# A change to a kernel

A Trainium2 kernel in raw Bass. Each change is traced through the code before it is run; then its result is given, and at the end why.

## The kernel

This version passes the check below. Parts that the changes do not touch are left out, as marked.

~~~python
from contextlib import ExitStack
import concourse.bass as bass
from concourse import mybir
F32 = mybir.dt.float32
BF16 = mybir.dt.bfloat16
ALU = mybir.AluOpType
ACT = mybir.ActivationFunctionType
AX = mybir.AxisListType
# ... lines 9 to 14 stand in the diff
    F0 = dram["L0_ffn_w1"].shape[2]
# ... lines 16 to 22 left out
    SCALE = float(DH) ** -0.5
# ... lines 24 to 35 stand in the diff
            return ctx.enter_context(nc.sbuf_tensor(name, shape, dt))
        def sem(name):
            return ctx.enter_context(nc.semaphore(name))
# ... lines 39 to 62 left out
        ident = sb("ident", [P, P])
# ... lines 64 to 69 left out
        sel_c = sb("sel_c", [P, 2, P], BF16)
        rev = sb("rev", [P, NT, E])
        power = sb("power", [P, 2, NT * E])
        rel_stack = sb("rel_stack", [P, 2 * T], BF16)
# ... lines 74 to 81 stand in the diff
        tmp = sb("tmp", [P, NT, D])
        xn_t = sb("xn_t", [P, T])
        h_t = sb("h_t", [P, T])
        c_t = sb("c_t", [LAT, T])
# ... lines 86 to 91 stand in the diff
        o_t["rel"] = o_t["mla"]
# ... lines 93 to 95 left out
        rstd = sb("rstd", [P, NT])
# ... lines 97 to 111 stand in the diff
        crow = sb("crow", [P, P], BF16)
        crow_mid = sb("crow_mid", [2, P])
        hid_a = probs[:, 0:3 * T].rearrange("p (n t) -> p n t", n=3)
        hid_b = probs[:, 3 * T:6 * T].rearrange("p (n t) -> p n t", n=3)
        hid_c = probs[:, 6 * T:9 * T].rearrange("p (n t) -> p n t", n=3)
# ... lines 117 to 123 stand in the diff
        s_load = sem("weights_loaded")
# ... lines 125 to 131 left out
        s_pow = sem("powers_done")
        s_gs = sem("power_inputs_ready")
# ... lines 134 to 138 left out
        s_proj = {a: sem("qk_projected_" + a) for a in ATT}
        s_vproj = {a: sem("v_projected_" + a) for a in ATT}
        s_lat = sem("latent_projected")
        s_ct = sem("c_t_copied")
        s_qkf = {a: sem("qk_copied_" + a) for a in ATT}
# ... lines 144 to 155 stand in the diff
        s_or = {a: sem("o_raw_copied_" + a) for a in ATT}
        s_ort = {a: sem("o_raw_transposed_" + a) for a in ATT}
        s_on = {a: sem("o_normalised_" + a) for a in ATT}
        s_ot = {a: sem("o_transposed_" + a) for a in ATT}
        s_otc = {a: sem("o_t_copied_" + a) for a in ATT}
# ... lines 161 to 171 left out
        s_wp = {0: sem("combine_split_0"), 1: sem("combine_split_1")}
# ... lines 173 to 181 left out
        s_dist = sem("squared_distance")
# ... lines 183 to 189 stand in the diff
        s_rc = sem("rel_max_over_keys")
        s_rct = sem("rel_max_row_transposed")
        s_rcs = sem("rel_max_split")
        s_rsh = sem("rel_scores_shifted")
        s_link2 = sem("rel_vector_chain")
# ... lines 195 to 211 left out
            loads.append((wd[:, e, :, :], dram["L1_ffn_W2"][e].rearrange("(c p) d -> p c d", p=CW)))
# ... lines 213 to 218 stand in the diff
            tail = NREL - 256
            relx = probs[0:DH, 0:1024]
            sp.dma_start(relx[:, 0:256], rel_t[:, tail:NREL]).then_inc(s_relx, 16)
            sp.dma_start(relx[:, 256:256 + NREL], rel_t).then_inc(s_relx, 16)
            with nc.allow_non_contiguous_dma(reason="one row repeated, and short biases"):
                for dst, src in bias_loads:
                    sp.dma_start(dst.rearrange("p e c -> p (e c)"), src).then_inc(s_load, 16)
                for dst, src in loads:
                    sp.dma_start(dst, src).then_inc(s_load, 16)
# ... lines 228 to 233 left out
            sp.wait_ge(s_rel_sp, 48)
            for n in range(2):
                for s, p in enumerate((0, 1, 2, 0, 1, 0)):
                    sp.dma_start(rel_stack[64 * n + DH * s:64 * n + DH * s + DH, n:2 * T],
                                 rel_d[p][:, 0:2 * T - n]).then_inc(s_rel_ld, 16)
            sp.wait_ge(s_load, NLOAD)
            sp.wait_ge(s_vset, 3)
            sp.wait_ge(s_out, 16)
            with sp.Fori(0, B) as i:
# ... lines 243 to 282 stand in the diff
        @block.gpsimd
        def _(pool):
            made = [0]
            def done(ins):
                made[0] += 1
                ins.then_inc(s_const, 1)
# ... lines 289 to 313 left out
            for n in range(2):
                keep(sel_c[:], ALU.not_equal, 1.0, -32 * n, [[-1, 2], [0, P]], 1)
                after()
# ... lines 317 to 328 stand in the diff
                return nc.scalar.activation(out, in_, ACT.Identity, bias=bias, scale=scale)
            act.wait_ge(s_load, NLOAD)
            act.wait_ge(s_vset, 3)
            with act.Fori(0, B) as i:
                def copy_qk(a, qbank, kbank, bq, bks):
                    if a != "win":
                        act.wait_ge(s_parts[{"mla": "win", "rel": "mla"}[a]], i * 2 + 2)
                    act.wait_ge(s_proj[a], i * 2 + 1)
# ... lines 337 to 342 stand in the diff
                ident_of(h_t[:], PS[:, 1, :], scale=col["L0_ffn_g1"][:, 0:1]).then_inc(s_xnt, 1)
                act.wait_ge(s_lat, i + 1)
# ... lines 345 to 350 stand in the diff
                    act.wait_ge(s_st["win"], i * (H // 2) + n + 1)
# ... lines 352 to 354 left out
                    nc.scalar.activation(p2[:, :, 0:3 * WQ], PS[:, b:b + 2, 0:3 * WQ], ACT.Exp)
                    nc.scalar.activation(p2[:, :, 3 * WQ:3 * WQ + P],
# ... lines 357 to 362 stand in the diff
                    act.wait_ge(s_st["mla"], i * H + h + 1)
                    b = 3 * (h % 2)
                    o = (h // 4) % 2 * 5120 + (h % 4) * 1280
                    nc.scalar.activation(probs[:, o:o + 1280],
                                         PS[:, b:b + 3, :].rearrange("p b c -> p (b c)")[:, 0:1280],
                                         ACT.Exp).then_inc(s_ex["mla"], 1)
# ... lines 369 to 373 left out
                nc.scalar.activation(tc[:, 5], tc[:, 4], ACT.Exp).then_inc(s_ge[0], 1)
# ... lines 375 to 381 left out
                ident_of(y_t, PS[:, 6, :], bias=col["L0_attn_bo"][:, 0:1]).then_inc(s_yc[0], 1)
# ... lines 383 to 399 stand in the diff
                    if n >= 3:
                        act.wait_ge(s_hu, i * N1 + n - 2)
                    nc.scalar.activation(hid_a[0:CW, n % 3], PS[0:CW, 2 * (n % 2), :], ACT.Silu,
# ... lines 403 to 409 stand in the diff
            cnt = [0]
            def link0(ins):
                cnt[0] += 1
                ins.then_inc(s_link0, 1)
# ... lines 414 to 417 left out
            v.memset(k_stack[0:96], 0.0)
            v.memset(k_stack[96:P], 1.0)
# ... lines 420 to 425 stand in the diff
            v.memset(vm[:, :, :, DH:DH + 1], 1.0)
# ... lines 427 to 446 left out
            with dve.Fori(0, B) as i:
                def link(ins):
                    cnt[0] += 1
                    ins.then_inc(s_link, 1)
                    dve.wait_ge(s_link, i * NLINK + cnt[0])
                def norm(src, dst, n, eps, rms, out_sem, out_value):
# ... lines 453 to 463 left out
                    else:
                        v.tensor_scalar_add(rvar[:], mv[:, :, 1], eps).then_inc(s_gs, 1)
                    dve.wait_ge(s_pow, i * 5 + n + 1)
                    for j in range(NT):
                        if rms:
                            last = v.tensor_scalar_mul(dst[:, j], src[:, j], rstd[:, j:j + 1])
                        else:
                            last = v.tensor_scalar(dst[:, j], src[:, j], mv[:, j, 0:1], rstd[:, j:j + 1],
                                                   ALU.subtract, ALU.mult)
                    last.then_inc(out_sem, 1)
# ... lines 474 to 484 stand in the diff
                    link(v.tensor_tensor(k_f[:], k_f[:], k_parts[:, 0], ALU.subtract))
                    v.tensor_copy(qd[1], q)
                    link(v.tensor_copy(k_parts[:, 1], k_f[:]))
                    v.tensor_tensor(qd[2], q, qd[1], ALU.subtract).then_inc(s_parts[a], 1)
                    v.tensor_tensor(k_parts[:, 2], k_f[:], k_parts[:, 1], ALU.subtract).then_inc(s_parts[a], 1)
                def copy_v(a, dst, bank, bias):
                    dve.wait_ge(s_vproj[a], i + 1)
                    out = dst[:, :, :, 0:DH]
                    src = PS[:, bank, :].rearrange("p (j h d) -> p j h d", j=NT, h=H)
                    if bias is None:
                        v.tensor_copy(out, src).then_inc(s_v[a], 1)
                    else:
                        for j in range(NT):
# ... lines 498 to 510 stand in the diff
                        v.tensor_copy(o_raw[:, g, :], PS[:, 6 + g % 2, :]).then_inc(s_or[a], 1)
                def normalise(a):
                    dve.wait_ge(s_ort[a], i + 1)
                    src = PS[:, 0:4, :].rearrange("p j (h c) -> p j h c", h=H)
# ... lines 515 to 545 left out
                def split_combine(k, bank):
                    dve.wait_ge(s_cbt[k], i + 1)
                    src = PS[0:E, bank, :]
# ... lines 549 to 554 left out
                    v.tensor_copy(wparts[64:64 + E], wt_f).then_inc(s_wp[k], 1)
# ... lines 556 to 559 left out
# ... lines 560 to 574 stand in the diff
                    b = 2 * (n % 3)
# ... lines 576 to 584 stand in the diff
                link(v.tensor_tensor(xn[:].rearrange("p j d -> p (j d)"), PS[:, 6, :],
# ... lines 586 to 617 left out
                v.tensor_scalar_max(top[:, 7], top[:, 7], 1e-12).then_inc(s_gs, 1)
# ... lines 619 to 659 stand in the diff
# ... lines 660 to 676 left out
        def _(pe):
            mm = nc.tensor.matmul
# ... lines 679 to 681 left out
            with pe.Fori(0, B) as i:
# ... lines 683 to 686 left out
                def by_token(bank, x_t, w, n):
# ... lines 688 to 696 stand in the diff
# ... lines 697 to 707 left out
                mm(PS[:, 3, :], W["L0_attn_Wk"][:], xn_t[:], start=True, stop=True).then_inc(s_proj["win"], 1)
                by_token(4, xn_t, W["L0_attn_Wv"][:], D).then_inc(s_vproj["win"], 1)
                pe.wait_ge(s_xnt, i * 3 + 2)
                mm(PS[:, 5, :], W["L0_ffn_Wq"][:], h_t[:], start=True, stop=True).then_inc(s_proj["mla"], 1)
                mm(PS[0:LAT, 6, :], wdkv[:], h_t[:], start=True, stop=True).then_inc(s_lat, 1)
                pe.wait_ge(s_ct, i + 1)
                mm(PS[:, 7, :], wuk[:], c_t[:], start=True, stop=True).then_inc(s_proj["mla"], 1)
                by_token(0, c_t, wuv[:], D).then_inc(s_vproj["mla"], 1)
# ... lines 716 to 740 stand in the diff
                        h = 2 * n + r
                        for kt in range(NT):
# ... lines 743 to 745 left out
                            mm(out, k_stack[:, h, kt * P:kt * P + P], q_stack[:, h, kt * P:kt * P + w],
                               start=first, stop=True, skip_group_check=True)
# ... lines 748 to 753 stand in the diff
                    p4 = probs[:, g % 2 * 5120:g % 2 * 5120 + 2560].rearrange("p (r c) -> p r c", r=4)
# ... lines 755 to 761 stand in the diff
                    last.then_inc(s_pv["win"], 1)
# ... lines 763 to 766 left out
# ... lines 767 to 773 stand in the diff
                    keys = P * (j + 1)
                    if n >= 3:
                        pe.wait_ge(s_mx["mla"], i * len(MLA_MAX) + n - 2)
                    for r in range(nh):
                        h = h0 + r
                        c = (r % per) * keys
                        mm(PS[:, b + r // per, c:c + keys], q_stack[:, h, j * P:j * P + P], k_stack[:, h, 0:keys],
                           start=(r % per == 0), stop=True, skip_group_check=True)
# ... lines 782 to 791 stand in the diff
                        w = T - kt * P
                        mm(PS[:, b + bank, c:c + w], k_stack[:, h, kt * P:kt * P + P], q_stack[:, h, kt * P:T],
                           start=first, stop=True, skip_group_check=True)
                        last = mm(PS[:, b + bank, c:c + P], identb[:], causal_kq[:], start=False, stop=True,
# ... lines 796 to 801 stand in the diff
                    p4 = probs[:, g % 2 * 5120:g % 2 * 5120 + 5120].rearrange("p (r c) -> p r c", r=4)
# ... lines 803 to 809 stand in the diff
                for h in range(H):
# ... lines 811 to 814 left out
                pe.wait_ge(s_or["mla"], i * 4 + 4)
# ... lines 816 to 859 left out
                mm(PS[:, 1, :], W["L1_attn_Wq"][:], xn_t[:], start=True, stop=True).then_inc(s_proj["rel"], 1)
                mm(PS[:, 2, :], W["L1_attn_Wk"][:], xn_t[:], start=True, stop=True).then_inc(s_proj["rel"], 1)
                by_token(3, xn_t, W["L1_attn_Wv"][:], D).then_inc(s_vproj["rel"], 1)
                by_token(4, xn_t, cen_t[:], E).then_inc(s_dist, 1)
                pe.wait_ge(s_cb[1], i + 1)
# ... lines 865 to 930 stand in the diff
# ... lines 931 to 936 left out
                pe.wait_ge(s_otc["rel"], i + 1)
# ... lines 938 to 978 left out
~~~

## The check

Each version is built for the chip and then run in the instruction-level simulator with its race detector on. The run must end, and the outputs must be finite and agree with the reference within bounds. A version can fail by a data race, a semaphore race, a deadlock, NaN or inf, wrong values, a read of memory that it has not written, or a refusal by the build. The simulator fills memory that was never written with NaN and refuses most reads of bytes that still belong to an earlier tile.

## Change 1, to the kernel above

~~~diff
--- before.py
+++ after.py
@@ -9,6 +9,8 @@
 def two_layers(nc, dram):
     B, T, D = dram["L0_attn_x"].shape
     H, DH = 16, 8
+    HT = H // 2
+    LB = 32
     P = 128
     NT = T // P
     E = dram["L0_ffn_gate_w"].shape[1]
@@ -24,12 +26,14 @@
     LOW = -1e30
     NREL = dram["L1_attn_rel_emb"].shape[0]
     QP = 3 * T + 1
+    VW = 16
     SHIFT = 112
-    HT = H // 2
-    LB = 32
     NCONST = 28
-    MLA_MAX = [(j, h0, n, n // 2) for j, n in ((0, 8), (1, 4), (2, 2), (3, 2)) for h0 in range(0, H, n)]
-    NS = 8
+    MLA_MAX = [(j, h0, n, n // 2) for half in (0, HT) for j, n in ((0, 8), (1, 4), (2, 2), (3, 2))
+               for h0 in range(half, half + HT, n)]
+    WIN_MAX = [(j, h0) for half in (0, HT) for j in range(NT) for h0 in range(half, half + HT, 4)]
+    NS = NT * (P // LB) * 2
+    NSQ = NS // NT
     ctx = ExitStack()
     with ctx:
         def sb(name, shape, dt=F32):
@@ -74,8 +78,8 @@
         q_stack = sb("q_stack", [P, H, T], BF16)
         k_stack = sb("k_stack", [P, H, T], BF16)
         probs = sb("probs", [P, 2 * 4 * 1280])
-        v0 = sb("v0", [P, NT, H, 32])
-        vm = sb("vm", [P, NT, H, 32])
+        v0 = sb("v0", [P, NT, H, VW])
+        vm = sb("vm", [P, NT, H, VW])
         x = sb("x", [P, NT, D])
         xn = sb("xn", [P, NT, D])
         x1 = sb("x1", [P, NT, D])
@@ -86,6 +90,7 @@
         q_f = sb("q_f", [P, T])
         k_f = sb("k_f", [P, T])
         q_parts = sb("q_parts", [P, 2 * QP], BF16)
+        q_plain = sb("q_plain", [P, 3, T], BF16)
         k_parts = sb("k_parts", [P, 3, T], BF16)
         o_raw = sb("o_raw", [P, 4, T])
         o_t = {"win": sb("o_t_win", [P, T]), "mla": sb("o_t_mla", [P, T])}
@@ -97,15 +102,13 @@
         rvar = sb("rvar", [P, NT])
         wt_full = sb("wt_full", [E, T])
         wt_mid = sb("wt_mid", [E, T], BF16)
-        negmax = sb("negmax", [P, 2 * H, NT])
-        cpart = sb("cpart", [NT * H, 2, P], BF16)
+        negmax = sb("negmax", [P, 2, 4 * HT, NT])
+        cpart = sb("cpart", [NT * HT, 2, 2, P], BF16)
         rden = sb("rden", [P, NT, H])
         top = sb("top", [P, 8, NT, E])
         tc = sb("tc", [P, 8, NT])
         wparts = sb("wparts", [P, T], BF16)
         wt_f = c_t[0:E, :]
-        q_win = sb("q_win", [P, H, P], BF16)
-        rel_win = sb("rel_win", [P, 640], BF16)
         mcol = sb("mcol", [P, 2, HT * LB])
         cm = sb("cm", [P, 2])
         pause = sb("pause", [P, 1])
@@ -117,7 +120,8 @@
         y_t = probs[:, 9 * T:10 * T]
         PS = ctx.enter_context(nc.psum_tensor("ps", [P, 8, 512], F32))
         scr = {(a, n): nc.dram_tensor(f"scr_{a}_{n}", [3 * DH, H, T], BF16, kind="Internal").ap()
-               for a in ("win", "mla", "rel") for n in ("qe", "qo", "k")}
+               for a, names in (("win", ("q", "k")), ("mla", ("q", "k")), ("rel", ("qe", "qo", "k")))
+               for n in names}
         zrow_d = nc.dram_tensor("zrow_d", [2, H * T], BF16, kind="Internal").ap()
         rel_d = nc.dram_tensor("rel_d", [3, DH, 1024], BF16, kind="Internal").ap()
         ATT = ("win", "mla", "rel")
@@ -144,12 +148,14 @@
         s_parts = {a: sem("parts_split_" + a) for a in ATT}
         s_v = {a: sem("v_copied_" + a) for a in ATT}
         s_scr = {a: sem("parts_stored_" + a) for a in ATT}
-        s_stk = {a: sem("stack_loaded_" + a) for a in ATT}
+        s_stk = {a: sem("q_stack_loaded_" + a) for a in ATT}
+        s_zero = sem("upper_key_rows_cleared")
+        s_stkk = {a: sem("k_stack_loaded_" + a) for a in ATT}
         s_sc = {a: sem("scores_for_max_" + a) for a in ("win", "mla")}
         s_mx = {a: sem("max_taken_" + a) for a in ("win", "mla")}
         s_mxt = {a: sem("max_transposed_" + a) for a in ("win", "mla")}
         s_cp = {a: sem("max_split_" + a) for a in ("win", "mla")}
-        s_sh = {a: sem("shift_rows_loaded_" + a) for a in ("win", "mla")}
+        s_sh = {(a, n): sem(f"shift_rows_{n}_loaded_{a}") for a in ("win", "mla") for n in range(2)}
         s_st = {a: sem("scores_t_" + a) for a in ("win", "mla")}
         s_ex = {a: sem("probs_ready_" + a) for a in ATT}
         s_pv = {a: sem("pv_done_" + a) for a in ATT}
@@ -183,7 +189,6 @@
         s_x1 = sem("x1_done")
         s_x2 = sem("x2_done")
         s_out = sem("zero_rows_and_out_stored")
-        s_qw = sem("rel_windows_copied")
         s_rs = sem("rel_scores")
         s_rm = sem("rel_max_over_key_tiles")
         s_rmt = sem("rel_max_transposed")
@@ -213,6 +218,9 @@
         bias_loads = [(bg[:], dram["L1_ffn_bg"]),
                       (bu[:], dram["L1_ffn_b1"])]
         NLOAD = 16 * (len(loads) + 2)
+        SCR = {"win": 16 * 6, "mla": 16 * 6, "rel": 16 * 9}
+        QST = {"win": 16 * 4, "mla": 16 * 4, "rel": 16 * 7}
+        KST = {"win": 16 * 3, "mla": 16 * 3, "rel": 16 * 6}
         @block.sync
         def _(sp):
             rel_t = dram["rel_emb_t"]
@@ -243,40 +251,46 @@
                 def store_parts(a):
                     sp.wait_ge(s_parts[a], i * 2 + 2)
                     for p in range(3):
-                        for n, src in (("qe", q_parts[:, p * T:p * T + T]),
-                                       ("qo", q_parts[:, 3 * T + p * T:3 * T + p * T + T]),
-                                       ("k", k_parts[:, p, :])):
+                        if a == "rel":
+                            parts = (("qe", q_parts[:, p * T:p * T + T]),
+                                     ("qo", q_parts[:, 3 * T + p * T:3 * T + p * T + T]))
+                        else:
+                            parts = (("q", q_plain[:, p, :]),)
+                        for n, src in parts + (("k", k_parts[:, p, :]),):
                             dst = scr[a, n][DH * p:DH * p + DH].rearrange("d h t -> h d t")
                             sp.dma_start(dst, src).then_inc(s_scr[a], 16)
-                def load_stack(a):
-                    sp.wait_ge(s_scr[a], i * 144 + 144)
+                def load_q_stack(a):
+                    sp.wait_ge(s_scr[a], i * SCR[a] + SCR[a])
                     sp.dma_start(q_stack[SHIFT:SHIFT + 2].rearrange("p h t -> p (h t)"), zrow_d)\
                       .then_inc(s_stk[a], 16)
-                    for n, name in enumerate(("qe", "qo")):
-                        for s, p in enumerate((0, 0, 0, 1, 1, 2)):
+                    for n, name in enumerate(("qe", "qo") if a == "rel" else ("q",)):
+                        for s, m, p in ((0, 3, 0), (3, 2, 1), (5, 1, 2)):
                             r = 64 * n + DH * s
-                            sp.dma_start(q_stack[r:r + DH], scr[a, name][DH * p:DH * p + DH])\
+                            src = scr[a, name][DH * p:DH * p + DH].rearrange("(o d) h t -> o d (h t)", o=1)
+                            sp.dma_start(q_stack[r:r + DH * m], src.to_broadcast([m, DH, H * T]))\
                               .then_inc(s_stk[a], 16)
-                        for s, m in ((0, 3), (3, 2), (5, 1)):
-                            r = 64 * n + DH * s
-                            sp.dma_start(k_stack[r:r + DH * m], scr[a, "k"][0:DH * m])\
-                              .then_inc(s_stk[a], 16)
-                def load_shift(a):
-                    sp.wait_ge(s_cp[a], i + 1)
+                def load_shift(a, half):
+                    sp.wait_ge(s_cp[a], i * 2 + half + 1)
                     for p in range(2):
-                        dst = q_stack[SHIFT + p:SHIFT + p + 1].rearrange("o h (j q) -> o (h j) q", j=NT)
-                        sp.dma_start(dst, cpart[:, p, :]).then_inc(s_sh[a], 16)
+                        dst = q_stack[SHIFT + p:SHIFT + p + 1, half * HT:half * HT + HT]\
+                            .rearrange("o h (j q) -> o (h j) q", j=NT)
+                        sp.dma_start(dst, cpart[:, half, p, :]).then_inc(s_sh[a, half], 16)
                 sp.dma_start(x[:], dram["L0_attn_x"][i].rearrange("(j p) d -> p j d", p=P)).then_inc(s_x, 16)
                 store_parts("win")
-                load_stack("win")
+                load_q_stack("win")
                 store_parts("mla")
-                load_shift("win")
+                load_shift("win", 0)
+                load_shift("win", 1)
                 sp.wait_ge(s_pv["win"], i * 4 + 4)
-                load_stack("mla")
-                load_shift("mla")
+                load_q_stack("mla")
+                load_shift("mla", 0)
+                load_shift("mla", 1)
                 store_parts("rel")
                 sp.wait_ge(s_pv["mla"], i * 4 + 4)
-                load_stack("rel")
+                load_q_stack("rel")
+                sp.wait_ge(s_rsh, i * NS + NS)
+                sp.dma_start(k_stack[64:SHIFT].rearrange("p h t -> p (h t)"),
+                             zrow_d[0:1].to_broadcast([SHIFT - 64, H * T])).then_inc(s_zero, 16)
                 sp.wait_ge(s_x2, i + 1)
                 sp.dma_start(dram["out"][i].rearrange("(j p) d -> p j d", p=P), x1[:]).then_inc(s_out, 16)
             sp.wait_ge(s_out, 16 * B + 16)
@@ -317,12 +331,19 @@
             keep(band_qk[:], ALU.is_ge, LOW, WIN - 1 - WIN, [[1, WQ]], -1)
             keep(band_kq[:], ALU.is_ge, LOW, WIN - 1, [[-1, WQ]], 1)
             with pool.Fori(0, B) as i:
-                for n in range(4):
+                def power_of(n):
                     pool.wait_ge(s_gs, i * 5 + n + 1)
-                    nc.gpsimd.tensor_tensor(rstd[:], rvar[:], power[:, 1, 0:NT], ALU.pow).then_inc(s_pow, 1)
-                pool.wait_ge(s_gs, i * 5 + 5)
-                nc.gpsimd.tensor_tensor(top[:, 0], top[:, 7], power[:, 0, :].rearrange("p (j e) -> p j e", e=E),
-                                        ALU.pow).then_inc(s_pow, 1)
+                    if n == 4:
+                        nc.gpsimd.tensor_tensor(top[:, 0], top[:, 7],
+                                                power[:, 0, :].rearrange("p (j e) -> p j e", e=E),
+                                                ALU.pow).then_inc(s_pow, 1)
+                    else:
+                        nc.gpsimd.tensor_tensor(rstd[:], rvar[:], power[:, 1, 0:NT], ALU.pow).then_inc(s_pow, 1)
+                power_of(0)
+                power_of(1)
+                power_of(2)
+                power_of(3)
+                power_of(4)
         @block.scalar
         def _(act):
             def ident_of(out, in_, bias=0.0, scale=1.0):
@@ -337,6 +358,12 @@
                     ident_of(q_f[:], PS[:, qbank, :], bias=bq).then_inc(s_qkf[a], 1)
                     act.wait_ge(s_proj[a], i * 2 + 2)
                     ident_of(k_f[:], PS[:, kbank, :], bias=bks, scale=SCALE).then_inc(s_qkf[a], 1)
+                def load_k_stack(a):
+                    act.wait_ge(s_scr[a], i * SCR[a] + SCR[a])
+                    for n in range(2 if a == "rel" else 1):
+                        for s, m in ((0, 3), (3, 2), (5, 1)):
+                            r = 64 * n + DH * s
+                            act.dma_start(k_stack[r:r + DH * m], scr[a, "k"][0:DH * m]).then_inc(s_stkk[a], 16)
                 act.wait_ge(s_tr, i * 3 + 1)
                 ident_of(xn_t[:], PS[:, 0, :]).then_inc(s_xnt, 1)
                 act.wait_ge(s_tr, i * 3 + 2)
@@ -345,6 +372,7 @@
                 ident_of(c_t[:], PS[0:LAT, 6, :]).then_inc(s_ct, 1)
                 copy_qk("win", 2, 3, col["L0_attn_bq"][:, 0:1], bk0s[:, 0:1])
                 copy_qk("mla", 5, 7, 0.0, 0.0)
+                load_k_stack("win")
                 for n in range(H // 2):
                     if n >= 4 and n % 2 == 0:
                         act.wait_ge(s_pv["win"], i * 4 + n // 2 - 1)
@@ -357,6 +385,7 @@
                                          PS[:, b + 2, 0:2 * P].rearrange("p (r c) -> p r c", r=2),
                                          ACT.Exp).then_inc(s_ex["win"], 1)
                 act.wait_ge(s_pv["win"], i * 4 + 4)
+                load_k_stack("mla")
                 for h in range(H):
                     if h >= 8 and h % 4 == 0:
                         act.wait_ge(s_pv["mla"], i * 4 + h // 4 - 1)
@@ -383,17 +412,20 @@
                 act.wait_ge(s_tr, i * 3 + 3)
                 ident_of(xn_t[:], PS[:, 0, :]).then_inc(s_xnt, 1)
                 copy_qk("rel", 1, 2, col["L1_attn_bq"][:, 0:1], bk1s[:, 0:1])
+                load_k_stack("rel")
                 act.wait_ge(s_gd[1], i + 1)
                 nc.scalar.activation(tc[:, 5], tc[:, 4], ACT.Exp).then_inc(s_ge[1], 1)
                 pr = probs[:, 0:NT * H * P].rearrange("p (k h l) -> p k h l", k=NT, h=H)
-                with act.Fori(0, NT) as lq:
-                    for t in range(NS):
-                        act.wait_ge(s_rsh, i * 32 + lq * 8 + t + 1)
-                        lb, hh = t // 2, t % 2
-                        b = 2 * (t % 3)
-                        src = PS[:, b:b + 2, :].rearrange("p b (k h l) -> p (b k) h l", k=2, h=HT)
-                        nc.scalar.activation(pr[:, :, hh * HT:hh * HT + HT, lb * LB:lb * LB + LB], src,
-                                             ACT.Exp).then_inc(s_ex["rel"], 1)
+                for t in range(NS):
+                    q, hh = t // 2, t % 2
+                    if t >= NSQ and t % NSQ == 0:
+                        act.wait_ge(s_pv["rel"], i * 4 + t // NSQ)
+                    act.wait_ge(s_rsh, i * NS + t + 1)
+                    b = 2 * (t % 3)
+                    l = q % (P // LB) * LB
+                    nc.scalar.activation(pr[:, :, hh * HT:hh * HT + HT, l:l + LB],
+                                         PS[:, b:b + 2, :].rearrange("p b (k h l) -> p (b k) h l", k=2, h=HT),
+                                         ACT.Exp).then_inc(s_ex["rel"], 1)
                 N1 = E * C1
                 for n in range(N1):
                     act.wait_ge(s_up[1], i * N1 + n + 1)
@@ -403,7 +435,7 @@
                                          bias=bg[:, n // C1, n % C1:n % C1 + 1]).then_inc(s_si[1], 1)
                 act.wait_ge(s_yo[1], i + 1)
                 ident_of(y_t, PS[:, 6, :], bias=col["L1_attn_bo"][:, 0:1]).then_inc(s_yc[1], 1)
-        NLINK = 72
+        NLINK = 74
         @block.vector
         def _(dve):
             v = nc.vector
@@ -420,6 +452,7 @@
             v.memset(crow[:], 0.0)
             v.memset(q_parts[:], 0.0)
             v.memset(negmax[:], 0.0)
+            v.memset(PS[:, 6:8, :], 0.0)
             v.memset(v0[:], 0.0)
             link0(v.memset(vm[:], 0.0))
             v.memset(v0[:, :, :, DH:DH + 1], 1.0)
@@ -474,11 +507,16 @@
                     dve.wait_ge(out_sem, out_value)
                 def split_parts(a):
                     if a != "win":
-                        dve.wait_ge(s_scr[{"mla": "win", "rel": "mla"}[a]], i * 144 + 144)
+                        before = {"mla": "win", "rel": "mla"}[a]
+                        dve.wait_ge(s_scr[before], i * SCR[before] + SCR[before])
                     dve.wait_ge(s_qkf[a], i * 2 + 2)
-                    q = q_f[:].rearrange("p (u n) -> p n u", n=2)
-                    qp = q_parts[:].rearrange("p (n x) -> p n x", n=2)
-                    qd = [qp[:, :, p * T:p * T + T - 1:2] for p in range(3)]
+                    if a == "rel":
+                        q = q_f[:].rearrange("p (u n) -> p n u", n=2)
+                        qp = q_parts[:].rearrange("p (n x) -> p n x", n=2)
+                        qd = [qp[:, :, p * T:p * T + T - 1:2] for p in range(3)]
+                    else:
+                        q = q_f[:]
+                        qd = [q_plain[:, p] for p in range(3)]
                     v.tensor_copy(qd[0], q)
                     link(v.tensor_copy(k_parts[:, 0], k_f[:]))
                     v.tensor_tensor(q, q, qd[0], ALU.subtract)
@@ -498,13 +536,13 @@
                             last = v.tensor_tensor(out[:, j], src[:, j],
                                                    bias[:].rearrange("p (h d) -> p h d", h=H), ALU.add)
                         last.then_inc(s_v[a], 1)
-                def split_max(a):
-                    dve.wait_ge(s_mxt[a], i + 1)
+                def split_max(a, half):
+                    dve.wait_ge(s_mxt[a], i * 2 + half + 1)
                     if a == "mla":
-                        dve.wait_ge(s_sh["win"], i * 32 + 32)
-                    src = PS[0:NT * H, 6, 0:P]
-                    link(v.tensor_copy(cpart[:, 0], src))
-                    v.tensor_tensor(cpart[:, 1], src, cpart[:, 0], ALU.subtract).then_inc(s_cp[a], 1)
+                        dve.wait_ge(s_sh["win", half], i * 32 + 32)
+                    src = PS[0:NT * HT, 6, half * P:half * P + P]
+                    link(v.tensor_copy(cpart[:, half, 0], src))
+                    v.tensor_tensor(cpart[:, half, 1], src, cpart[:, half, 0], ALU.subtract).then_inc(s_cp[a], 1)
                 def copy_o_raw(a):
                     for g in range(4):
                         dve.wait_ge(s_pv[a], i * 4 + g + 1)
@@ -560,15 +598,16 @@
                 copy_v("win", v0, 4, bv0)
                 split_parts("mla")
                 copy_v("mla", vm, 0, None)
-                for n in range(16):
-                    j, g = n // 4, n % 4
+                for n, (j, h0) in enumerate(WIN_MAX):
                     b = 2 * (n % 3)
                     lo = WIN if j == 0 else 0
                     dve.wait_ge(s_sc["win"], i * 16 + n + 1)
                     src = PS[:, b:b + 2, 0:2 * WQ].rearrange("p b (h c) -> p b h c", h=2)[:, :, :, lo:WQ]
-                    v.tensor_reduce(negmax[:, 4 * g:4 * g + 4, j], src, AX.X, ALU.max, negate=True)\
+                    v.tensor_reduce(negmax[:, h0 // HT, h0 % HT:h0 % HT + 4, j], src, AX.X, ALU.max, negate=True)\
                      .then_inc(s_mx["win"], 1)
-                split_max("win")
+                    if n == len(WIN_MAX) // 2 + 2:
+                        split_max("win", 0)
+                split_max("win", 1)
                 copy_o_raw("win")
                 normalise("win")
                 for n, (j, h0, nh, per) in enumerate(MLA_MAX):
@@ -576,9 +615,11 @@
                     keys = P * (j + 1)
                     dve.wait_ge(s_sc["mla"], i * len(MLA_MAX) + n + 1)
                     src = PS[:, b:b + 2, 0:per * keys].rearrange("p b (h c) -> p b h c", h=per)
-                    v.tensor_reduce(negmax[:, h0:h0 + nh, j], src, AX.X, ALU.max, negate=True)\
-                     .then_inc(s_mx["mla"], 1)
-                split_max("mla")
+                    v.tensor_reduce(negmax[:, h0 // HT, h0 % HT:h0 % HT + nh, j], src, AX.X, ALU.max,
+                                    negate=True).then_inc(s_mx["mla"], 1)
+                    if n == len(MLA_MAX) // 2 + 2:
+                        split_max("mla", 0)
+                split_max("mla", 1)
                 copy_o_raw("mla")
                 normalise("mla")
                 dve.wait_ge(s_mot, i + 1)
@@ -619,41 +660,42 @@
                 dve.wait_ge(s_pow, i * 5 + 5)
                 top_two(1)
                 split_combine(1, 5)
-                with dve.Fori(0, NT) as lq:
-                    dve.wait_ge(s_stk["rel"], i * 304 + 304)
-                    v.tensor_copy(q_win[:], q_stack[:, :, bass.ds(lq * P, P)])
-                    v.tensor_copy(rel_win[:], rel_stack[:, bass.ds(3 * P - lq * P, 640)]).then_inc(s_qw, 1)
-                    def max_tile(t):
-                        b = 2 * (t % 3)
-                        dve.wait_ge(s_rs, i * 32 + lq * 8 + t + 1)
-                        src = PS[:, b:b + 2, :].rearrange("p b (k c) -> p c (b k)", k=2)
-                        if t >= 2:
-                            dve.wait_ge(s_rmt, i * 32 + lq * 8 + t - 1)
-                        v.tensor_reduce(mcol[:, t % 2], src, AX.X, ALU.max).then_inc(s_rm, 1)
-                    def max_row(t):
-                        dve.wait_ge(s_rmt, i * 32 + lq * 8 + t + 1)
-                        v.tensor_reduce(cm[:], PS[:, 6, 0:2 * P].rearrange("p (c k) -> p c k", c=2), AX.X, ALU.max,
-                                        negate=True).then_inc(s_rc, 1)
-                        dve.wait_ge(s_rct, i * 32 + lq * 8 + t + 1)
-                        src = PS[0:2, 6, 2 * P:3 * P]
-                        if t >= 1:
-                            dve.wait_ge(s_rsh, i * 32 + lq * 8 + t)
-                        link2(v.tensor_copy(crow[0:2], src))
-                        link2(v.tensor_tensor(crow_mid[:], src, crow[0:2], ALU.subtract))
-                        v.tensor_copy(crow[32:34], crow_mid[:]).then_inc(s_rcs, 1)
-                    cnt2 = [0]
-                    def link2(ins):
-                        cnt2[0] += 1
-                        ins.then_inc(s_link2, 1)
-                        dve.wait_ge(s_link2, i * 64 + lq * 16 + cnt2[0])
-                    for t in range(NS + 1):
-                        if t >= 1:
-                            max_row(t - 1)
-                        if t < NS:
-                            max_tile(t)
-                    dve.wait_ge(s_pv["rel"], i * 4 + lq + 1)
-                    v.tensor_copy(o_raw[:, :, bass.ds(lq * P, P)],
+                base = i * NS
+                cnt2 = [0]
+                def link2(ins):
+                    cnt2[0] += 1
+                    ins.then_inc(s_link2, 1)
+                    dve.wait_ge(s_link2, i * 2 * NS + cnt2[0])
+                def max_tile(t):
+                    b = 2 * (t % 3)
+                    dve.wait_ge(s_rs, base + t + 1)
+                    src = PS[:, b:b + 2, :].rearrange("p b (k c) -> p c (b k)", k=2)
+                    if t >= 2:
+                        dve.wait_ge(s_rmt, base + t - 1)
+                    v.tensor_reduce(mcol[:, t % 2], src, AX.X, ALU.max).then_inc(s_rm, 1)
+                def max_row(t):
+                    dve.wait_ge(s_rmt, base + t + 1)
+                    v.tensor_reduce(cm[:], PS[:, 6, 0:2 * P].rearrange("p (c k) -> p c k", c=2), AX.X, ALU.max,
+                                    negate=True).then_inc(s_rc, 1)
+                    dve.wait_ge(s_rct, base + t + 1)
+                    src = PS[0:2, 6, 2 * P:3 * P]
+                    if t >= 1:
+                        dve.wait_ge(s_rsh, base + t)
+                    link2(v.tensor_copy(crow[0:2], src))
+                    link2(v.tensor_tensor(crow_mid[:], src, crow[0:2], ALU.subtract))
+                    v.tensor_copy(crow[32:34], crow_mid[:]).then_inc(s_rcs, 1)
+                def copy_quarter(q):
+                    dve.wait_ge(s_pv["rel"], i * 4 + q + 1)
+                    v.tensor_copy(o_raw[:, :, q * P:q * P + P],
                                   PS[:, 7, :].rearrange("p (g l) -> p g l", g=4)).then_inc(s_or["rel"], 1)
+                for t in range(NS + 1):
+                    if t >= 1:
+                        max_row(t - 1)
+                    if t < NS:
+                        max_tile(t)
+                    if t > NSQ and t % NSQ == 1 and t < NS:
+                        copy_quarter(t // NSQ - 1)
+                copy_quarter(NT - 1)
                 normalise("rel")
                 N1 = E * C1
                 for n in range(N1):
@@ -688,9 +730,10 @@
                     for j in range(NT):
                         last = mm(PS[:, bank, j * n:j * n + n], x_t[:, j * P:j * P + P], w, start=True, stop=True)
                     return last
-                def transpose_max(a, groups):
-                    pe.wait_ge(s_mx[a], i * groups + groups)
-                    nc.tensor.transpose(PS[:, 6, 0:P], negmax[:].rearrange("p h j -> p (h j)"), ident[:])\
+                def transpose_max(a, half, groups):
+                    pe.wait_ge(s_mx[a], i * groups + (half + 1) * groups // 2)
+                    nc.tensor.transpose(PS[:, 6, half * P:half * P + P],
+                                        negmax[:, half].rearrange("p h j -> p (h j)"), ident[:])\
                       .then_inc(s_mxt[a], 1)
                 def finish(a):
                     for j in range(NT):
@@ -716,25 +759,28 @@
                 pe.wait_ge(s_qkf["mla"], i * 2 + 2)
                 pe.wait_ge(s_v["win"], i + 1)
                 pe.wait_ge(s_v["mla"], i + 1)
-                pe.wait_ge(s_stk["win"], i * 304 + 304)
-                for n in range(16):
-                    j, g = n // 4, n % 4
+                pe.wait_ge(s_stk["win"], i * QST["win"] + QST["win"])
+                pe.wait_ge(s_stkk["win"], i * KST["win"] + KST["win"])
+                for n, (j, h0) in enumerate(WIN_MAX):
                     b = 2 * (n % 3)
                     lo = WIN if j == 0 else 0
                     if n >= 3:
                         pe.wait_ge(s_mx["win"], i * 16 + n - 2)
                     for r in range(4):
-                        h = 4 * g + r
+                        h = h0 + r
                         c = (r % 2) * WQ
                         out = PS[:, b + r // 2, c + lo:c + WQ]
                         mm(out, q_stack[:, h, j * P:j * P + P], k_stack[:, h, j * P - WIN + lo:j * P + P],
                            start=(r % 2 == 0), stop=True, skip_group_check=True)
                         last = mm(out, identb[:], band_qk[:, lo:WQ], start=False, stop=True, skip_group_check=True)
                     last.then_inc(s_sc["win"], 1)
-                transpose_max("win", 16)
-                pe.wait_ge(s_sh["win"], i * 32 + 32)
+                    if n == len(WIN_MAX) // 2 + 1:
+                        transpose_max("win", 0, len(WIN_MAX))
+                transpose_max("win", 1, len(WIN_MAX))
                 def win_scores(n):
                     b = 3 * (n % 2)
+                    if n % 4 == 0:
+                        pe.wait_ge(s_sh["win", n // 4], i * 32 + 32)
                     if n >= 2:
                         pe.wait_ge(s_ex["win"], i * 8 + n - 1)
                     for r in range(2):
@@ -748,6 +794,8 @@
                             last = mm(out, identb[:], band_kq[:, 0:w], start=False, stop=True, skip_group_check=True)
                     last.then_inc(s_st["win"], 1)
                 def win_pv(g):
+                    if g == 0:
+                        pe.wait_ge(s_cp["win"], i * 2 + 2)
                     pe.wait_ge(s_ex["win"], i * 8 + 2 * g + 2)
                     if g >= 2:
                         pe.wait_ge(s_or["win"], i * 4 + g - 1)
@@ -755,7 +803,7 @@
                     for kt in range(NT):
                         w = WQ if kt < NT - 1 else P
                         for r in range(4):
-                            last = mm(PS[32 * r:32 * r + 32, 6 + g % 2, kt * P:kt * P + w],
+                            last = mm(PS[32 * r:32 * r + VW, 6 + g % 2, kt * P:kt * P + w],
                                       v0[:, kt, 4 * g + r, :], p4[:, r, kt * WQ:kt * WQ + w],
                                       start=(kt == 0), stop=True, skip_group_check=True,
                                       tile_position=(0, 32 * r))
@@ -767,7 +815,8 @@
                 win_pv(3)
                 pe.wait_ge(s_or["win"], i * 4 + 4)
                 finish("win")
-                pe.wait_ge(s_stk["mla"], i * 304 + 304)
+                pe.wait_ge(s_stk["mla"], i * QST["mla"] + QST["mla"])
+                pe.wait_ge(s_stkk["mla"], i * KST["mla"] + KST["mla"])
                 pe.wait_ge(s_otc["win"], i + 1)
                 for n, (j, h0, nh, per) in enumerate(MLA_MAX):
                     b = 2 * (n % 3)
@@ -782,10 +831,13 @@
                         last = mm(PS[:, b + r // per, c + keys - P:c + keys], identb[:], causal_qk[:],
                                   start=False, stop=True, skip_group_check=True)
                     last.then_inc(s_sc["mla"], 1)
-                transpose_max("mla", len(MLA_MAX))
-                pe.wait_ge(s_sh["mla"], i * 32 + 32)
+                    if n == len(MLA_MAX) // 2 + 1:
+                        transpose_max("mla", 0, len(MLA_MAX))
+                transpose_max("mla", 1, len(MLA_MAX))
                 def mla_scores(h):
                     b = 3 * (h % 2)
+                    if h % HT == 0:
+                        pe.wait_ge(s_sh["mla", h // HT], i * 32 + 32)
                     if h >= 2:
                         pe.wait_ge(s_ex["mla"], i * H + h - 1)
                     for kt, (bank, c, first) in enumerate(((0, 0, True), (1, 0, True), (2, 0, True), (1, 384, False))):
@@ -796,6 +848,8 @@
                                   skip_group_check=True)
                     last.then_inc(s_st["mla"], 1)
                 def mla_pv(g):
+                    if g == 0:
+                        pe.wait_ge(s_cp["mla"], i * 2 + 2)
                     pe.wait_ge(s_ex["mla"], i * H + 4 * g + 4)
                     if g >= 2:
                         pe.wait_ge(s_or["mla"], i * 4 + g - 1)
@@ -803,7 +857,7 @@
                     for kt, c in enumerate((0, 512, 1024, 896)):
                         w = T - kt * P
                         for r in range(4):
-                            last = mm(PS[32 * r:32 * r + 32, 6 + g % 2, kt * P:T], vm[:, kt, 4 * g + r, :],
+                            last = mm(PS[32 * r:32 * r + VW, 6 + g % 2, kt * P:T], vm[:, kt, 4 * g + r, :],
                                       p4[:, r, c:c + w], start=(kt == 0), stop=True, skip_group_check=True,
                                       tile_position=(0, 32 * r))
                     last.then_inc(s_pv["mla"], 1)
@@ -865,66 +919,72 @@
                 for j in range(NT):
                     last = nc.tensor.transpose(PS[0:E, 5, j * P:j * P + P], top[:, 6, j, :], ident[:])
                 last.then_inc(s_cbt[1], 1)
-                with pe.Fori(0, NT) as lq:
-                    pe.wait_ge(s_wp[1], i + 1)
-                    pe.wait_ge(s_qkf["rel"], i * 2 + 2)
-                    pe.wait_ge(s_v["rel"], i + 1)
-                    pe.wait_ge(s_qw, i * 4 + lq + 1)
-                    base = i * 32 + lq * 8
-                    def scores(t, half):
-                        lb, hh = t // 2, t % 2
-                        bank = 2 * (t % 3) + half
-                        if half == 0 and t >= 3:
-                            pe.wait_ge(s_ex["rel"], base + t - 2)
-                        qs = q_win[:, hh * HT:hh * HT + HT, lb * LB:lb * LB + LB]
-                        out = PS[:, bank, :].rearrange("p (k h l) -> p k h l", k=2, h=HT)
-                        for k in range(2):
-                            kt = 2 * half + k
-                            for h in range(HT):
-                                mm(out[:, k, h, :], k_stack[:, hh * HT + h, kt * P:kt * P + P], qs[:, h, :],
-                                   start=(k == 0 and h == 0), stop=True, skip_group_check=True)
-                            for u in range(LB // 2):
-                                c = kt * P + P - 1 - (lb * LB + 2 * u)
-                                last = mm(out[:, k, :, 2 * u:2 * u + 2], rel_win[:, c:c + P], qs[:, :, 2 * u:2 * u + 2],
-                                          start=False, stop=True, skip_group_check=True)
-                        if half == 1:
-                            last.then_inc(s_rs, 1)
-                    def transpose_tile_max(t):
-                        pe.wait_ge(s_rm, base + t + 1)
+                pe.wait_ge(s_wp[1], i + 1)
+                pe.wait_ge(s_qkf["rel"], i * 2 + 2)
+                pe.wait_ge(s_v["rel"], i + 1)
+                pe.wait_ge(s_stk["rel"], i * QST["rel"] + QST["rel"])
+                pe.wait_ge(s_stkk["rel"], i * KST["rel"] + KST["rel"])
+                base = i * NS
+                def scores(t, kt):
+                    l0, hh = t // 2 * LB, t % 2
+                    if kt == 0 and t >= 3:
+                        pe.wait_ge(s_ex["rel"], base + t - 2)
+                    qs = q_stack[:, hh * HT:hh * HT + HT, l0:l0 + LB]
+                    out = PS[:, 2 * (t % 3) + kt // 2, kt % 2 * 2 * P:kt % 2 * 2 * P + 2 * P]\
+                        .rearrange("p (h l) -> p h l", h=HT)
+                    for h in range(HT):
+                        mm(out[:, h, :], k_stack[:, hh * HT + h, kt * P:kt * P + P], qs[:, h, :],
+                           start=(kt % 2 == 0 and h == 0), stop=True, skip_group_check=True)
+                    for u in range(LB // 2):
+                        c = kt * P + T - 1 - (l0 + 2 * u)
+                        last = mm(out[:, :, 2 * u:2 * u + 2], rel_stack[:, c:c + P], qs[:, :, 2 * u:2 * u + 2],
+                                  start=False, stop=True, skip_group_check=True)
+                    if kt == NT - 1:
+                        last.then_inc(s_rs, 1)
+                def transpose_tile_max(t):
+                    pe.wait_ge(s_rm, base + t + 1)
+                    for c in range(2):
+                        last = nc.tensor.transpose(PS[:, 6, c * P:c * P + P], mcol[:, t % 2, c * P:c * P + P],
+                                                   ident[:])
+                    last.then_inc(s_rmt, 1)
+                def transpose_row_max(t):
+                    pe.wait_ge(s_rc, base + t + 1)
+                    nc.tensor.transpose(PS[0:2, 6, 2 * P:3 * P], cm[:], ident[:]).then_inc(s_rct, 1)
+                def shift(t):
+                    pe.wait_ge(s_rcs, base + t + 1)
+                    for k in range(4):
                         for c in range(2):
-                            last = nc.tensor.transpose(PS[:, 6, c * P:c * P + P], mcol[:, t % 2, c * P:c * P + P],
-                                                       ident[:])
-                        last.then_inc(s_rmt, 1)
-                    def transpose_row_max(t):
-                        pe.wait_ge(s_rc, base + t + 1)
-                        nc.tensor.transpose(PS[0:2, 6, 2 * P:3 * P], cm[:], ident[:]).then_inc(s_rct, 1)
-                    def shift(t):
-                        pe.wait_ge(s_rcs, base + t + 1)
-                        for k in range(4):
-                            for c in range(2):
-                                last = mm(PS[:, 2 * (t % 3) + k // 2, (k % 2) * 2 * P + c * P:(k % 2) * 2 * P + c * P + P],
-                                          sel_c[:, c, :], crow[:], start=False, stop=True, skip_group_check=True)
-                        last.then_inc(s_rsh, 1)
-                    for t in range(NS + 2):
-                        if t < NS:
-                            scores(t, 0)
-                        if t >= 2:
-                            shift(t - 2)
-                        if 1 <= t <= NS:
-                            transpose_tile_max(t - 1)
-                        if t < NS:
-                            scores(t, 1)
-                        if 1 <= t <= NS:
-                            transpose_row_max(t - 1)
-                    pe.wait_ge(s_ex["rel"], base + NS)
+                            last = mm(PS[:, 2 * (t % 3) + k // 2, (k % 2) * 2 * P + c * P:(k % 2) * 2 * P + c * P + P],
+                                      sel_c[:, c, :], crow[:], start=False, stop=True, skip_group_check=True)
+                    last.then_inc(s_rsh, 1)
+                def sum_quarter(q):
+                    pe.wait_ge(s_ex["rel"], base + (q + 1) * NSQ)
+                    if q >= 1:
+                        pe.wait_ge(s_or["rel"], i * 4 + q)
                     pr = probs[:, 0:NT * H * P].rearrange("p (k h l) -> p k h l", k=NT, h=H)
                     for g in range(4):
                         for kt in range(NT):
                             for r in range(4):
-                                last = mm(PS[32 * r:32 * r + 32, 7, g * P:g * P + P], v0[:, kt, 4 * g + r, :],
+                                last = mm(PS[32 * r:32 * r + VW, 7, g * P:g * P + P], v0[:, kt, 4 * g + r, :],
                                           pr[:, kt, 4 * g + r, :], start=(g == 0 and kt == 0), stop=True,
                                           skip_group_check=True, tile_position=(0, 32 * r))
                     last.then_inc(s_pv["rel"], 1)
+                for t in range(NS + 2):
+                    if t < NS:
+                        scores(t, 0)
+                        scores(t, 1)
+                    if t >= 2:
+                        shift(t - 2)
+                    if t < NS:
+                        scores(t, 2)
+                    if 1 <= t <= NS:
+                        transpose_tile_max(t - 1)
+                    if t < NS:
+                        scores(t, 3)
+                    if 1 <= t <= NS:
+                        transpose_row_max(t - 1)
+                    if t > NSQ and t % NSQ == 1:
+                        sum_quarter(t // NSQ - 1)
                 pe.wait_ge(s_or["rel"], i * 4 + 4)
                 finish("rel")
                 def up1(n):
~~~

### Trace

1. The hunks, in order:
- Constants: `VW = 16`, `MLA_MAX` and `WIN_MAX` ordered by head half, `NS` = 4*4*2 = 32, `NSQ` = 8.
- Buffers: `v0`/`vm` narrowed, `q_plain` added, `negmax` [P,2,32,4], `cpart` [32,2,2,P], `q_win`/`rel_win` dropped.
- Semaphores: `s_stkk`, `s_zero` and per-half `s_sh` added, `s_qw` removed, totals `SCR`, `QST`, `KST`.
- SP: broadcast Q loads, half shifts, a DMA of zeros to `k_stack[64:112]`.
- Pool: power loop unrolled.
- ACT: `load_k_stack`, 32 flat rel tiles.
- DVE: PSUM banks 6 and 7 memset, plain split, half maxima, flat rel loop, `NLINK` 74.
- PE: half transposes in bank 6, 16-row PV outputs, flat rel loop with `sum_quarter`.

2. DMA totals. A win store issues 3 parts times 2 names = 6 DMAs, which is `SCR` 96. A rel store issues 9, which is 144. Q loads are 1+3 = 4 or 1+6 = 7. K loads are 3 or 6. All match the constants. A Q load of m=3 carries 3*8*8192 = 196608 elements, and `q_stack[0:24]` holds 24*16*512 = 196608. Parts land in the order 0,0,0,1,1,2 as before.

3. Half maxima. `WIN_MAX` has 2*4*2 = 16 entries, 8 per half. PE issues transpose 0 after n=9 and waits for `s_mx` 8. DVE consumes it after n=10. `MLA_MAX` has 11 per half: transpose after n=12 waits for 11, split after n=13. Can transpose 1 write bank 6 while DVE reads half 0? It waits for 16 (or 22) maxima, and DVE issues the last ones after `split_max(a, 0)`, so no. PV group 0 waits for `s_cp` at `i * 2 + 2` before it touches bank 6. Two more `split_max` calls add one link each: 72+2 = 74.

4. Shift rows. Half 0 writes heads 0 to 7 of partitions 112 and 113 while PE still reads heads 8 to 15. The bytes are disjoint, and half 0's score reads ended before the maxima that `s_cp` follows. `win_scores(4)` reads head 8 and waits on `s_sh["win", 1]`; `mla_scores(8)` does likewise. `cpart` halves are reused after `s_sh["win", half]` reaches its 32. This order holds.

5. 16-row PV. Do rows 16 to 31 of each quadrant reach `copy_o_raw` unwritten? `v.memset(PS[:, 6:8, :], 0.0)` fills them with fp32 zeros before the loop, and the later PE work depends on DVE results. Under the PSUM page of the Trainium skill a matmul leaves the data of inactive rows in its quadrant alone, so they stay finite. Normalised output uses the low columns of each head. No NaN source shows here.

6. Rel indices. For query l, c = kt*128 + 511 - l with l even in each pair. Its smallest value is 511-510 = 1 and its largest end is 384+511+128 = 1023, within 1024. The old expression, 3*128 - lq*128 + kt*128 + 127 - local, gives the same value. Each kt fills 256 columns, two per bank, with start at even kt.

7. Rel pipeline. At t=9 PE issues scores 9, shift 7, tile transpose 8, row transpose 8, then `sum_quarter(0)`, which needs `s_ex` 8. ACT tile 7 needs `s_rsh` 8, given by shift 7. ACT tile 8 waits for `s_pv` 1. DVE at t=9 finishes row 8 and tile 9 before waiting for `s_pv` 1. A middle trip, t=17, repeats with q=1 and `s_or` 1. The last trip, t=33, handles q=3 after shift 31 at t=33, and DVE's final `copy_quarter(3)` matches it. No cycle. Bank 6's tile transposes are rewritten only after `s_rm` from a `max_tile` that follows the previous `max_row`, and its row transpose only after `s_rc`, so bank reads and writes stay apart. `s_link2` advances 64 a batch, equal to `2 * NS`.

8. ACT's `load_k_stack("rel")` blocks until the rel parts are stored. That needs DVE's split before any DVE work awaiting `s_ge[1]`; the order of those calls is in left-out lines, and the printed lines show no cycle.

9. Upper key rows. For win and mla only rows 0 to 47 of `k_stack` are loaded now, yet matmuls contract all 128 partitions. In batch 0 rows 96 to 111 start at 1.0 and depend on zero queries there; that memset is left out. After rel, `q_stack[64:112]` keeps the odd queries and `k_stack[64:112]` the rel keys. Batch 1's win scores are right only when those keys are zero.

10. Who orders the zeros? SP waits `s_rsh` at `i * NS + NS`, which closes the prior reads, then issues the DMA with `.then_inc(s_zero, 16)`. No wait on `s_zero` is printed anywhere, and unchanged left-out lines cannot name a new semaphore. In batch 1 PE waits `s_stk["win"]` = 128 and `s_stkk["win"]` = 96, counted by other DMAs to other rows, then reads `k_stack[:, h, ...]`, rows 64 to 111 included. ACT's rel load also overwrites those rows without waiting for the clearing DMA.

11. Might a later DMA on the SP queue close it? The Trainium skill's page on DMA says completion is not FIFO per issuing engine, and that the ordering an author has is the first DMA's completion semaphore. The same page does say that a semaphore increment lands after all earlier writes of that SDMA engine, so a full 16-engine DMA issued later, such as the `x` load, could cover the zeros physically. Whether the race detector credits that is not established. No explicit wait on `s_zero` stands between the write and the reads when B exceeds 1.

12. Weighing: counts, rel indices and bank hand-offs close. The leading suspicion is the clearing DMA against batch 1's win score matmuls. In time the DMA would probably finish well before, so values would stay right, and the expected report is a data race on `k_stack[64:112]`. The doubt is whether the detector accepts the queue's increment ordering.

Verdict before the run: it fails with a data race (chance of passing: 35 in 100).

### Result

The version passed the check.

## Why change 1 passed

A near version failed with a semaphore race:

~~~text
SemaphoreRace: SP (I-168) increments semaphore 149:shift_rows_loaded_win from 32 to 48 and is not ordered after PE (I-2583)'s wait for it >= 32, which can be met by SP (I-165) (incremented it to 16), SP (I-166) (incremented it to 32) and also by SP (I-166) (incremented it to 32) and this update: on hardware the wait may pass after either.
~~~

From that version to this one (the hunks that bear on the fault; 6 others are left out):

~~~diff
--- before.py
+++ after.py
@@ -150,4 +150,5 @@
         s_scr = {a: sem("parts_stored_" + a) for a in ATT}
         s_stk = {a: sem("q_stack_loaded_" + a) for a in ATT}
+        s_zero = sem("upper_key_rows_cleared")
         s_stkk = {a: sem("k_stack_loaded_" + a) for a in ATT}
         s_sc = {a: sem("scores_for_max_" + a) for a in ("win", "mla")}
@@ -155,5 +156,5 @@
         s_mxt = {a: sem("max_transposed_" + a) for a in ("win", "mla")}
         s_cp = {a: sem("max_split_" + a) for a in ("win", "mla")}
-        s_sh = {a: sem("shift_rows_loaded_" + a) for a in ("win", "mla")}
+        s_sh = {(a, n): sem(f"shift_rows_{n}_loaded_{a}") for a in ("win", "mla") for n in range(2)}
         s_st = {a: sem("scores_t_" + a) for a in ("win", "mla")}
         s_ex = {a: sem("probs_ready_" + a) for a in ATT}
@@ -274,5 +275,5 @@
                         dst = q_stack[SHIFT + p:SHIFT + p + 1, half * HT:half * HT + HT]\
                             .rearrange("o h (j q) -> o (h j) q", j=NT)
-                        sp.dma_start(dst, cpart[:, half, p, :]).then_inc(s_sh[a], 16)
+                        sp.dma_start(dst, cpart[:, half, p, :]).then_inc(s_sh[a, half], 16)
                 sp.dma_start(x[:], dram["L0_attn_x"][i].rearrange("(j p) d -> p j d", p=P)).then_inc(s_x, 16)
                 store_parts("win")
@@ -288,4 +289,7 @@
                 sp.wait_ge(s_pv["mla"], i * 4 + 4)
                 load_q_stack("rel")
+                sp.wait_ge(s_rsh, i * NS + NS)
+                sp.dma_start(k_stack[64:SHIFT].rearrange("p h t -> p (h t)"),
+                             zrow_d[0:1].to_broadcast([SHIFT - 64, H * T])).then_inc(s_zero, 16)
                 sp.wait_ge(s_x2, i + 1)
                 sp.dma_start(dram["out"][i].rearrange("(j p) d -> p j d", p=P), x1[:]).then_inc(s_out, 16)
@@ -540,5 +540,5 @@
                     dve.wait_ge(s_mxt[a], i * 2 + half + 1)
                     if a == "mla":
-                        dve.wait_ge(s_sh["win"], i * 64 + 64)
+                        dve.wait_ge(s_sh["win", half], i * 32 + 32)
                     src = PS[0:NT * HT, 6, half * P:half * P + P]
                     link(v.tensor_copy(cpart[:, half, 0], src))
@@ -781,5 +781,5 @@
                     b = 3 * (n % 2)
                     if n % 4 == 0:
-                        pe.wait_ge(s_sh["win"], i * 64 + 32 * (n // 4) + 32)
+                        pe.wait_ge(s_sh["win", n // 4], i * 32 + 32)
                     if n >= 2:
                         pe.wait_ge(s_ex["win"], i * 8 + n - 1)
@@ -838,5 +838,5 @@
                     b = 3 * (h % 2)
                     if h % HT == 0:
-                        pe.wait_ge(s_sh["mla"], i * 64 + 32 * (h // HT) + 32)
+                        pe.wait_ge(s_sh["mla", h // HT], i * 32 + 32)
                     if h >= 2:
                         pe.wait_ge(s_ex["mla"], i * H + h - 1)
~~~

The nearest break is the pair of half loads. PE's wait for half 0 follows transpose 1 in its queue, and `split_max("win", 1)` needs only that transpose. SP can therefore increment for half 1 before PE reaches the wait.

In the near version both halves counted on `s_sh["win"]`. The message shows SP I-168 raising it from 32 to 48, unordered after PE I-2583's wait for 32. Here each half has its own semaphore: `.then_inc(s_sh[a, half], 16)` is met by `pe.wait_ge(s_sh["win", n // 4], i * 32 + 32)`, so only the half's own two DMAs can fill the count. The rule comes from the message, and the DMA page agrees that early engine completions of a later DMA can fill a shared count.

The clearing DMA has no printed wait on `s_zero`. It starts after `sp.wait_ge(s_rsh, i * NS + NS)`, when the batch's key reads are done. In the next batch the `x` load follows it on SP. Both have outer sizes divisible by 16 (48 and 128), and a semaphore increment lands after all earlier writes of that SDMA engine, so DVE's wait for the full count of `x`, passed on to PE, orders the zeros before batch 1's scores. No run isolates it, and the value of `B` is not printed.

On a chip. No chip run of this version is shown, and a pass in the simulator leaves that open.

The trace in hindsight. Step 12 expected a failure, and the version passed. Step 10 took the missing wait on `s_zero` as leaving the DMA unordered. Step 11 weighed whether an increment that lands after that engine's earlier writes could cover the zeros, and did not rely on it. The destination has `SHIFT - 64` = 48 partitions and `x` has 128, so the k rule gives 16 engines for each, and batch 1's keys derive from that `x`, whose full count covers the zeros. The same holds for ACT's next rel load, which step 10 also listed.

Step 4 closed the halves on disjoint bytes and matching waits. It never asked whether half 1's increments could meet half 0's wait, the fault the near version had; the per-half keys in `s_sh[a, half]` answer it. Step 8 was left open at the omitted calls. The fault the trace feared, a race on `k_stack[64:112]`, was not reported in the passing run.

To carry over. When one load is split into halves, check that a wait for the first half cannot be met by the second half's increments. A later DMA on the same queue, waited for at its full count, orders an unwaited DMA's writes when it covers all its SDMA engines.
